# A Vector-engine block transpose of the attention accumulator added to the division step

A Trainium2 kernel in raw Bass, reviewed for correctness before it was run.

## The reference

~~~python
import numpy as np
import jax
import jax.numpy as jnp
def _softmax(x, axis=-1):
    return jax.nn.softmax(x, axis=axis)
def _gelu(x):
    return jax.nn.gelu(x, approximate=True)
def _silu(x):
    return jax.nn.silu(x)
def _sigmoid(x):
    return jax.nn.sigmoid(x)
def _layernorm(x, axis=-1, eps=1e-05):
    m = jnp.mean(x, axis=axis, keepdims=True)
    v = jnp.var(x, axis=axis, keepdims=True)
    return (x - m) / jnp.sqrt(v + eps)
def _scatter_add(tgt, idx, src, axis=0):
    return tgt.at[idx].add(src)
def _segment_sum(src, seg, n):
    return jax.ops.segment_sum(src, seg, n)
kernel_name = 'mk_seq_preln_d1_jaxref_r8_34f60e'
def setup_inputs(seed: int=0):
    np.random.seed(seed)
    _w = jnp.asarray
    def _L0_attn_setup():
        import jax, jax.numpy as jnp
        import numpy as np
        EPS = 1e-05
        NUM_HEADS = 16
        FEATURE_DIM = 16
        CHUNK = 64
        def _phi(x):
            f = x.shape[-1]
            return (x[..., :, None] * x[..., None, :]).reshape(*x.shape[:-1], f * f)
        key = jax.random.key(seed)
        ks = jax.random.split(key, 5)
        b, l, d = (4, 256, 128)
        h, f = (NUM_HEADS, FEATURE_DIM)
        hd = d // h
        scale = 0.02
        return {'hidden_states': jax.random.normal(ks[0], (b, l, d), jnp.float32), 'Wq': jax.random.normal(ks[1], (d, h * f), jnp.float32) * scale, 'Wk': jax.random.normal(ks[2], (d, h * f), jnp.float32) * scale, 'Wv': jax.random.normal(ks[3], (d, h * hd), jnp.float32) * scale, 'Wo': jax.random.normal(ks[4], (h * hd, d), jnp.float32) * scale}
    _L0_attn_in = _L0_attn_setup()
    def _L0_ffn_setup():
        import jax, jax.numpy as jnp
        import numpy as np
        B, S, D, E, K = (4, 256, 128, 8, 2)
        H = 4 * D
        key = jax.random.key(seed)
        ks = jax.random.split(key, 4)
        sc = lambda n: 1.0 / np.sqrt(n)
        return {'x': jax.random.normal(ks[0], (B, S, D), jnp.float32), 'gate_w': jax.random.normal(ks[1], (D, E), jnp.float32) * sc(D), 'gate_b': jnp.zeros((E,), jnp.float32), 'w1': jax.random.normal(ks[2], (E, D, H), jnp.float32) * sc(D), 'b1': jnp.zeros((E, H), jnp.float32), 'w2': jax.random.normal(ks[3], (E, H, D), jnp.float32) * sc(H), 'b2': jnp.zeros((E, D), jnp.float32)}
    _L0_ffn_in = _L0_ffn_setup()
    _d = {'L0_attn_hidden_states': _L0_attn_in['hidden_states'], 'L0_attn_Wq': _L0_attn_in['Wq'], 'L0_attn_Wk': _L0_attn_in['Wk'], 'L0_attn_Wv': _L0_attn_in['Wv'], 'L0_attn_Wo': _L0_attn_in['Wo'], 'L0_ffn_gate_w': _L0_ffn_in['gate_w'], 'L0_ffn_gate_b': _L0_ffn_in['gate_b'], 'L0_ffn_w1': _L0_ffn_in['w1'], 'L0_ffn_b1': _L0_ffn_in['b1'], 'L0_ffn_w2': _L0_ffn_in['w2'], 'L0_ffn_b2': _L0_ffn_in['b2']}
    _x0 = _d['L0_attn_hidden_states']
    _d['L0_attn_hidden_states'] = jax.random.normal(jax.random.fold_in(jax.random.key(seed), 1), (16, 256, 128), dtype=_x0.dtype)
    del _x0
    return _d
def reference(L0_attn_hidden_states, L0_attn_Wq, L0_attn_Wk, L0_attn_Wv, L0_attn_Wo, L0_ffn_gate_w, L0_ffn_gate_b, L0_ffn_w1, L0_ffn_b1, L0_ffn_w2, L0_ffn_b2):
    def _L0_attn_ref(hidden_states, Wq, Wk, Wv, Wo):
        import jax, jax.numpy as jnp
        import numpy as np
        EPS = 1e-05
        NUM_HEADS = 16
        FEATURE_DIM = 16
        CHUNK = 64
        def _phi(x):
            f = x.shape[-1]
            return (x[..., :, None] * x[..., None, :]).reshape(*x.shape[:-1], f * f)
        b, l, d = hidden_states.shape
        h, f = (NUM_HEADS, FEATURE_DIM)
        hd = d // h
        q = (hidden_states @ Wq).reshape(b, l, h, f).transpose(0, 2, 1, 3)
        k = (hidden_states @ Wk).reshape(b, l, h, f).transpose(0, 2, 1, 3)
        v = (hidden_states @ Wv).reshape(b, l, h, hd).transpose(0, 2, 1, 3)
        q = q * f ** (-0.5)
        n = l // CHUNK
        qc = q.reshape(b, h, n, CHUNK, f)
        kc = k.reshape(b, h, n, CHUNK, f)
        vc = v.reshape(b, h, n, CHUNK, hd)
        phi_q = _phi(qc)
        phi_k = _phi(kc)
        mask = jnp.tril(jnp.ones((CHUNK, CHUNK), dtype=q.dtype))
        def step(carry, inp):
            S, z = carry
            pq, pk, qi, ki, vi = inp
            inter_o = jnp.einsum('bhcf,bhfd->bhcd', pq, S)
            inter_z = jnp.einsum('bhcf,bhf->bhc', pq, z)
            A = jnp.einsum('bhcf,bhsf->bhcs', qi, ki) ** 2 * mask
            intra_o = jnp.einsum('bhcs,bhsd->bhcd', A, vi)
            intra_z = A.sum(-1)
            o = (inter_o + intra_o) / (inter_z + intra_z + EPS)[..., None]
            S = S + jnp.einsum('bhcf,bhcd->bhfd', pk, vi)
            z = z + pk.sum(2)
            return ((S, z), o)
        f2 = f * f
        S0 = jnp.zeros((b, h, f2, hd), q.dtype)
        z0 = jnp.zeros((b, h, f2), q.dtype)
        xs = (jnp.moveaxis(phi_q, 2, 0), jnp.moveaxis(phi_k, 2, 0), jnp.moveaxis(qc, 2, 0), jnp.moveaxis(kc, 2, 0), jnp.moveaxis(vc, 2, 0))
        _, o = jax.lax.scan(step, (S0, z0), xs)
        o = jnp.moveaxis(o, 0, 2).reshape(b, h, l, hd)
        o = o.transpose(0, 2, 1, 3).reshape(b, l, h * hd)
        return o @ Wo
    def _L0_ffn_ref(x, gate_w, gate_b, w1, b1, w2, b2):
        import jax, jax.numpy as jnp
        import numpy as np
        B, S, D, E, K = (4, 256, 128, 8, 2)
        H = 4 * D
        Bx, Sx, Dx = x.shape
        n_exp = w1.shape[0]
        logits = jnp.einsum('bsd,de->bse', x, gate_w) + gate_b
        scores = jax.nn.softmax(logits, axis=-1)
        topk_s, topk_i = jax.lax.top_k(scores, K)
        onehot = jax.nn.one_hot(topk_i, n_exp, dtype=scores.dtype)
        dispatch = jnp.einsum('bske,bsk->bse', onehot, topk_s)
        xf = x.reshape(-1, Dx)
        wf = dispatch.reshape(-1, n_exp)
        out = jnp.zeros_like(xf)
        for i in range(n_exp):
            wi = wf[:, i:i + 1]
            h = jax.nn.relu(xf * wi @ w1[i] + b1[i])
            y = h @ w2[i] + b2[i]
            out = jnp.where(wi > 0, y, out)
        return out.reshape(Bx, Sx, Dx)
    x = L0_attn_hidden_states
    x = x + _L0_attn_ref(_layernorm(x, axis=-1), L0_attn_Wq, L0_attn_Wk, L0_attn_Wv, L0_attn_Wo)
    x = x + _L0_ffn_ref(_layernorm(x, axis=-1), L0_ffn_gate_w, L0_ffn_gate_b, L0_ffn_w1, L0_ffn_b1, L0_ffn_w2, L0_ffn_b2)
    return x
_drawn_inputs = setup_inputs
def setup_inputs(seed=0):
    import zlib
    import numpy as np
    out = dict(_drawn_inputs(seed))
    spreads = {'L0_ffn_gate_b': (0.0, 0.1), 'L0_ffn_b1': (0.0, 0.1), 'L0_ffn_b2': (0.0, 0.1)}
    factors = {}
    for name, (base, spread) in spreads.items():
        noise = np.random.default_rng([zlib.crc32(name.encode()), seed]).standard_normal(out[name].shape)
        drawn = base * np.exp(spread * noise) if base else spread * noise
        out[name] = jnp.asarray(drawn.astype(out[name].dtype))
    for name, factor in factors.items():
        out[name] = (out[name] * factor).astype(out[name].dtype)
    return out
~~~

## The kernel before

This version passed the check below.

Parts that the change does not touch are left out, as marked.

~~~python
import math
import numpy as np
import concourse.bass as bass
from concourse import mybir
from contextlib import ExitStack
def after(engine, semaphore, count):
    if not (isinstance(count, int) and count <= 0):
        engine.wait_ge(semaphore, count)
def attention_moe_kernel(nc, x, Wq, Wk, Wv, Wo, gate_w, gate_b, w1, b1, w2, b2, out):
    fp32 = mybir.dt.float32
    bf16 = mybir.dt.bfloat16
    i32 = mybir.dt.int32
    ALU = mybir.AluOpType
    ACT = mybir.ActivationFunctionType
    AX = mybir.AxisListType
    NB, L, D = x.shape
    P = 128
    NTK = L // P
    H, F, HD = 16, 16, 8
    E, _, FF = w1.shape
    FC = FF // P
    TOK = NB * L
    LN_EPS = 1e-5
    ATT_EPS = 1e-5
    TINY = 1e-30
    Q_SCALE = float(F) ** -0.5
    HG = P // F
    NG = H // HG
    GROUPS = 4
    GH = H // GROUPS
    STRIP = 32
    SUB = 16
    SW = L + P
    PAIR = 2
    NP = NB // PAIR
    PT = PAIR * NTK
    DE = D + E
    ROWW = D + 3
    MEAN, FACTOR, IDCOL = D, D + 1, D + 2
    SHIFT = MEAN
    REGION = TOK + P
    PADDED = 3
    NOWHERE = TOK
    TILES = TOK // P + E - 1
    EARLY = NP - 2
    WAVE = EARLY * PT - (E - 1)
    LENGTH = (WAVE, TILES - WAVE)
    PACK, BITS = 8, 3
    WORDS = -(-max(LENGTH) // PACK)
    WIDE = WORDS * PACK
    XR, W1, Y, XWT = 20, 6, 10, 4
    region = nc.dram_tensor("expert_rows", (E * REGION + P, ROWW), fp32, kind="Internal").ap()
    ctx = ExitStack()
    with ctx:
        def sb(name, shape, dt=fp32):
            return ctx.enter_context(nc.sbuf_tensor(name, shape, dt))
        def sem(name):
            return ctx.enter_context(nc.semaphore(name))
        wq_sb = sb("wq_sb", [P, H * F])
        wk_sb = sb("wk_sb", [P, H * F])
        wv_sb = sb("wv_sb", [P, DE])
        wo_sb = sb("wo_sb", [P, DE])
        woT = sb("woT", [P, D])
        gw_sb = sb("gw_sb", [P, E])
        gb_sb = sb("gb_sb", [P, E])
        w1_t = [sb(f"w1_t{i}", [P, FF]) for i in range(W1)]
        w2_sb = sb("w2_sb", [P, E * FC * D])
        b1_rows = sb("b1_rows", [E * FC, P])
        b1_sb = sb("b1_sb", [P, E * FC])
        b2_sb = sb("b2_sb", [P, E * D])
        ident = sb("ident", [P, P])
        centre = sb("centre", [P, P])
        before = sb("before", [P, P], bf16)
        ones = sb("ones", [P, P], bf16)
        minus_half = sb("minus_half", [P, PAIR, NTK])
        parity_i = sb("parity_i", [P, 1], i32)
        parity = sb("parity", [P, 2])
        number1_i = sb("number1_i", [P, E], i32)
        number1 = sb("number1", [P, E])
        ties = sb("ties", [P, E, E])
        base = sb("base", [P, E])
        pad_rows = sb("pad_rows", [P, PADDED, ROWW])
        tile_i = sb("tile_i", [1, WIDE], i32)
        tile_no = sb("tile_no", [1, WIDE])
        tile_row = sb("tile_row", [1, WIDE])
        upto = sb("upto", [1, E, E])
        powers = sb("powers", [1, PACK])
        rows = sb("rows", [P, NB, NTK, ROWW])
        stats1 = sb("stats1", [P, NB, NTK, 6])
        mv1 = sb("mv1", [P, NB, NTK, 2])
        ve1 = sb("ve1", [P, NB, NTK])
        rstd1 = sb("rstd1", [P, NB, NTK])
        std1 = sb("std1", [P, NB, NTK])
        xn = [sb(f"xn{i}", [P, NTK, D]) for i in range(2)]
        xnT = [sb(f"xnT{i}", [P, L]) for i in range(2)]
        q_sb = [sb(f"q_sb{i}", [P, NG * L]) for i in range(2)]
        k_sb = [[sb(f"k_sb{i}{r}", [P, NG * L]) for r in range(2)] for i in range(2)]
        v_ext = [sb(f"v_ext{i}", [P, NTK, 2, H // 2, STRIP]) for i in range(2)]
        scores = [sb(f"scores{g}", [P, GH, 3, P]) for g in range(GROUPS)]
        u_sb = sb("u_sb", [P, NG * L])
        den = sb("den", [P, NG * NTK, HG])
        rden = sb("rden", [P, NG * NTK, HG])
        o_sb = sb("o_sb", [P, NTK, NG, HG * HD])
        oT = sb("oT", [P, L])
        stats2 = sb("stats2", [P, NB, NTK, 6])
        ve2 = sb("ve2", [P, NB, NTK])
        rstd2 = sb("rstd2", [P, NB, NTK])
        raw_x = sb("raw_x", [P, NB, NTK, E])
        raw = sb("raw", [P, NB, NTK, E])
        scaled = sb("scaled", [P, PT, E])
        logit = sb("logit", [P, PT, E])
        top = sb("top", [P, PT])
        shifted = sb("shifted", [P, PT, E])
        expo = sb("expo", [P, PT, E])
        esum = sb("esum", [P, PT])
        rsum = sb("rsum", [P, PT])
        score = sb("score", [P, PT, E])
        gap = sb("gap", [P, PT, E, E])
        ahead = sb("ahead", [P, PT, E, E])
        rank = sb("rank", [P, PT, E])
        best = sb("best", [P, PT, E])
        key = sb("key", [P, PT, E])
        chosen = sb("chosen", [P, PT])
        onehot = sb("onehot", [P, PT + PT + 1, E], bf16)
        place = sb("place", [P, PT, E])
        picked = sb("picked", [P, 2, PT, E])
        taken = sb("taken", [P, 2, PT])
        slot_i = sb("slot_i", [P, NB, NTK], i32)
        ntile_i = sb("ntile_i", [1, E], i32)
        below = sb("below", [1, E, E])
        passed = sb("passed", [1, WIDE, E])
        row_i = [sb(f"row_i{w}", [1, WIDE], i32) for w in range(2)]
        expert_i = [sb(f"expert_i{w}", [1, WORDS], i32) for w in range(2)]
        upto_w = sb("upto_w", [1, E + 1])
        less = sb("less", [1, E])
        step_b = sb("step_b", [1, E])
        tile_row_b = sb("tile_row_b", [1, WIDE])
        xr = [sb(f"xr{i}", [P, ROWW]) for i in range(XR)]
        xw = [sb(f"xw{i}", [P, D]) for i in range(2)]
        xwT = [sb(f"xwT{i}", [P, P]) for i in range(XWT)]
        hT = [sb(f"hT{i}", [P, FF]) for i in range(2)]
        y_sb = [sb(f"y_sb{i}", [P, D]) for i in range(Y)]
        sc = ctx.enter_context(nc.psum_tensor("sc", [P, GH, 512], fp32))
        av, p5, p6, p7 = [ctx.enter_context(nc.psum_tensor(n, [P, 512], fp32)) for n in ("av", "p5", "p6", "p7")]
        projected = p7[:, 0:NTK * DE].rearrange("p (j d) -> p j d", j=NTK)
        counted = p7[:, NTK * DE:NTK * DE + (PT + 1) * E]
        up_bank = [[sc[:, 0, :], sc[:, 1, :]], [sc[:, 2, :], sc[:, 3, :]]]
        xw_bank = p6[:, :]
        down_bank = [av[:, :], p5[:, :]]
        wk_in = sem("wk_in")
        attn_w = sem("attn_w")
        gate_in = sem("gate_in")
        bias_in = sem("bias_in")
        moe_w = sem("moe_w")
        pads_in = sem("pads_in")
        pool_const = sem("pool_const")
        pool_step = sem("pool_step")
        dve_const = sem("dve_const")
        gate_step = sem("gate_step")
        gate_made = sem("gate_made")
        x_in = [sem(f"x_in{b}") for b in range(NB)]
        ln1_step = sem("ln1_step")
        ln1_stats = sem("ln1_stats")
        ln1_var = sem("ln1_var")
        ln1_rstd = sem("ln1_rstd")
        xn_ready = sem("xn_ready")
        tn_done = sem("tn_done")
        xnT_ready = sem("xnT_ready")
        q_done = sem("q_done")
        k_done = sem("k_done")
        q_ready = sem("q_ready")
        k_ready = sem("k_ready")
        v_done = sem("v_done")
        v_ready = sem("v_ready")
        scored = sem("scored")
        squared = sem("squared")
        masked = sem("masked")
        av_done = sem("av_done")
        u_ready = sem("u_ready")
        tu_done = sem("tu_done")
        den_step = sem("den_step")
        o_ready = sem("o_ready")
        to_done = sem("to_done")
        oT_ready = sem("oT_ready")
        wo_done = sem("wo_done")
        x2_ready = sem("x2_ready")
        ln2_step = sem("ln2_step")
        ln2_stats = sem("ln2_stats")
        ln2_var = sem("ln2_var")
        ln2_rstd = sem("ln2_rstd")
        logit_step = sem("logit_step")
        shifted_ready = sem("shifted_ready")
        expo_ready = sem("expo_ready")
        route_step = sem("route_step")
        onehot_ready = sem("onehot_ready")
        prefix_done = sem("prefix_done")
        counts_read = sem("counts_read")
        place_step = sem("place_step")
        slots_ready = sem("slots_ready")
        rows_out = [sem(f"rows_out{w}") for w in range(2)]
        table_step = sem("table_step")
        left_ready = sem("left_ready")
        table_ready = [sem(f"table_ready{w}") for w in range(2)]
        xr_in = [sem(f"xr_in{i}") for i in range(XR)]
        xw_ready = sem("xw_ready")
        xwt_done = sem("xwt_done")
        xwT_ready = sem("xwT_ready")
        up_done = sem("up_done")
        hT_low = sem("hT_low")
        hT_high = sem("hT_high")
        w1_in = [sem(f"w1_in{i}") for i in range(W1)]
        b1_done = sem("b1_done")
        b1_ready = sem("b1_ready")
        down_done = sem("down_done")
        y_begun = sem("y_begun")
        y_ready = sem("y_ready")
        y_out = [sem(f"y_out{i}") for i in range(Y)]
        ATTN_WEIGHTS = 3 * 16
        MOE_WEIGHTS = 3 * 16
        PADS = (REGION // (PADDED * P) + 1) * 16
        CORE, LATE, TAIL, LOGITS, CHOICE, SEND = 1, 2, 3, 4, 5, 6
        PERIODS = range(-1, NB + CORE)
        def of(p, lag):
            return p - lag if 0 <= p - lag < NB else None
        def pair_of(p, lag):
            return (p - lag) // PAIR if 0 <= p - lag < NB and (p - lag) % PAIR == 0 else None
        def ln1_count(b):
            return b + 1 if b < PAIR else b // PAIR + PAIR
        def of_pair(t, k):
            return t[:, PAIR * k:PAIR * k + PAIR]
        def flat(ap):
            return ap.rearrange("p b j -> p (b j)")
        def loaded(engine, table, most):
            return nc.values_load_multi_w_load_instructions(
                table, engines=[engine.engine], min_val=0, max_val=most,
                skip_runtime_bounds_check_because="the table's entries are clamped to that range")[1]
        def experts(engine, w):
            engine.wait_ge(table_ready[w], 1)
            words = loaded(engine, expert_i[w][0:1, :], E ** PACK - 1)
            return [(words[t // PACK] >> (BITS * (t % PACK))) & (E - 1) for t in range(LENGTH[w])]
        def written(engine, t):
# ... lines 242 to 245 left out
        def _(sp):
# ... lines 247 to 290 left out
            SOON = 6
# ... lines 292 to 305 left out
        def _(act):
            def copy_gate():
                act.wait_ge(gate_step, 1)
                nc.scalar.copy(wv_sb[:, D:DE], av[:, 0:E]).then_inc(gate_made, 1)
                act.wait_ge(gate_step, 2)
                nc.scalar.copy(woT[:, :], p7[:, 0:D]).then_inc(gate_made, 1)
            def copy_gated_output():
                act.wait_ge(gate_step, 3)
                nc.scalar.copy(wo_sb[:, D:DE], av[:, 0:E]).then_inc(gate_made, 1)
            def square(b, g):
                act.wait_ge(scored, GROUPS * b + g + 1)
# ... lines 317 to 331 left out
            def copy_u(b):
                act.wait_ge(av_done, GROUPS * (b + 1))
                after(act, tu_done, b)
                nc.scalar.copy(u_sb[:, :], av[:, :]).then_inc(u_ready, 1)
            def copy_oT(b):
                act.wait_ge(to_done, b + 1)
# ... lines 338 to 416 left out
                                    base=0, pattern=[[1, P]], channel_multiplier=-1)
            nc.gpsimd.affine_select(out=ties[:, :, :], in_=ties[:, :, :], compare_op=ALU.is_gt, fill=TINY,
                                    base=0, pattern=[[1, E], [-1, E]], channel_multiplier=0)
            nc.gpsimd.iota(number1_i[:, :], pattern=[[1, E]], base=1, channel_multiplier=0)
            nc.gpsimd.iota(tile_i[:, :], pattern=[[1, WIDE]], base=0, channel_multiplier=0).then_inc(pool_step, 1)
            pool.wait_ge(pool_step, 3)
            nc.gpsimd.tensor_copy(number1[:, :], number1_i[:, :])
            nc.gpsimd.tensor_copy(tile_no[:, :], tile_i[:, :])
            def mask(b, g):
                pool.wait_ge(squared, GROUPS * b + g + 1)
                nc.gpsimd.affine_select(out=scores[g][:, :, 0:2, :], in_=scores[g][:, :, 0:2, :],
                                        compare_op=ALU.is_ge, fill=0.0, base=0,
                                        pattern=[[0, GH], [0, 2], [1, P]], channel_multiplier=-1).then_inc(masked, 1)
            def norm1_root(n, at):
                pool.wait_ge(ln1_stats, n)
                nc.gpsimd.tensor_scalar_add(ve1[:, at, :], mv1[:, at, :, 1], LN_EPS).then_inc(ln1_var, 1)
                pool.wait_ge(ln1_var, n)
                nc.gpsimd.tensor_tensor(rstd1[:, at, :], ve1[:, at, :], minus_half[:, 0:at.stop - at.start, :],
                                        ALU.pow).then_inc(ln1_rstd, 1)
            def norm2_root(k):
                pool.wait_ge(ln2_stats, PAIR * k + PAIR)
                nc.gpsimd.tensor_scalar_add(of_pair(ve2, k), of_pair(rows, k)[:, :, :, FACTOR],
                                            LN_EPS).then_inc(ln2_var, 1)
                pool.wait_ge(ln2_var, k + 1)
                nc.gpsimd.tensor_tensor(of_pair(rstd2, k), of_pair(ve2, k), minus_half[:, :, :],
                                        ALU.pow).then_inc(ln2_rstd, 1)
            def scatter(b):
                pool.wait_ge(slots_ready, b // PAIR + 1)
                if b == 0:
                    pool.wait_ge(pads_in, PADS)
                for j in range(NTK):
                    nc.gpsimd.indirect_dma_start(
                        out=region, out_offset=bass.IndirectOffsetOnAxis(ap=slot_i[:, b, j:j + 1], axis=0),
                        in_=rows[:, b, j, :], in_offset=None).then_inc(rows_out[b // (PAIR * EARLY)], 16)
            nc.gpsimd.memset(pad_rows[:, :, :], 0.0)
            nc.gpsimd.iota(rows[:, :, :, IDCOL].bitcast(i32), pattern=[[L, NB], [P, NTK]], base=0,
                           channel_multiplier=1).then_inc(pool_step, 1)
            pool.wait_ge(pool_step, 4)
            nc.gpsimd.memset(pad_rows[:, :, IDCOL].bitcast(i32), NOWHERE).then_inc(pool_const, 1)
            for b in range(PAIR):
                norm1_root(b + 1, slice(b, b + 1))
            def send_result(t):
                pool.wait_ge(y_ready, t + 1)
                nc.gpsimd.indirect_dma_start(
                    out=out.rearrange("b l d -> (b l) d"),
                    out_offset=bass.IndirectOffsetOnAxis(ap=xr[t % XR][:, IDCOL:IDCOL + 1].bitcast(i32), axis=0),
                    in_=y_sb[t % Y][:, :], in_offset=None,
                    bounds_check=TOK - 1, oob_is_err=False).then_inc(y_out[t % Y], 16)
            for p in PERIODS:
                core, send, roots1, logits = of(p, CORE), of(p, SEND), pair_of(p, -3), pair_of(p, LOGITS)
                if p == NB:
                    scatter(send)
                    scatter(send + 1)
                    norm2_root(logits)
                if core is not None:
                    mask(core, 0)
                if roots1 is not None and roots1 > 0:
                    norm1_root(ln1_count(PAIR * roots1), slice(PAIR * roots1, PAIR * roots1 + PAIR))
                if core is not None:
                    mask(core, 1)
                if logits is not None and p < NB:
                    norm2_root(logits)
                if core is not None:
                    mask(core, 2)
                if send is not None and p < NB:
                    scatter(send)
                if core is not None:
                    mask(core, 3)
            scatter(NB - 4)
            norm2_root(NP - 1)
            scatter(NB - 3)
            for t in range(TILES):
                if t == 8:
                    scatter(NB - 2)
                    scatter(NB - 1)
                send_result(t)
        @block.vector
        def _(dve):
            def norm1_stats(batches, n):
                for b in batches:
                    dve.wait_ge(x_in[b], 16)
                    for j in range(NTK):
                        ins = nc.vector.bn_stats(stats1[:, b, j, :], rows[:, b, j, 0:D])
                ins.then_inc(ln1_step, 1)
                dve.wait_ge(ln1_step, n)
                for b in batches:
                    for j in range(NTK):
                        ins = nc.vector.bn_aggr(mv1[:, b, j, :], stats1[:, b, j, :])
                ins.then_inc(ln1_stats, 1)
            def norm1_apply(b):
                dve.wait_ge(ln1_rstd, ln1_count(b))
                after(dve, tn_done, b - 1)
                for j in range(NTK):
                    ins = nc.vector.tensor_scalar(xn[b % 2][:, j, :], rows[:, b, j, 0:D], mv1[:, b, j, 0:1],
                                                  rstd1[:, b, j:j + 1], ALU.subtract, ALU.mult)
                ins.then_inc(xn_ready, 1)
                nc.vector.tensor_tensor(std1[:, b, :], ve1[:, b, :], rstd1[:, b, :], ALU.mult)
            dve.wait_ge(pool_step, 1)
            nc.vector.tensor_single_scalar(parity_i[:, :], parity_i[:, :], F, op=ALU.bitwise_and).then_inc(dve_const, 1)
            dve.wait_ge(dve_const, 1)
            nc.vector.tensor_scalar(parity[:, 0:1], parity_i[:, :], 0.0, None, ALU.is_equal)
            nc.vector.tensor_scalar(parity[:, 1:2], parity_i[:, :], 0.0, None, ALU.is_gt)
            for k in range(PACK):
                nc.vector.memset(powers[:, k:k + 1], float(E ** k))
            nc.vector.memset(upto_w[:, 0:1], 0.0)
            dve.wait_ge(pool_step, 2)
            nc.vector.tensor_scalar_add(centre[:, :], ident[:, :], -1.0 / D).then_inc(dve_const, 1)
            for b in range(PAIR):
                norm1_stats((b,), b + 1)
            norm1_apply(0)
            dve.wait_ge(pool_step, 3)
            nc.vector.tensor_scalar(upto[:, :, :], ties[0:1, :, :].rearrange("p a b -> p b a"), 0.0, None, ALU.is_gt)
            nc.vector.tensor_scalar(tile_row[:, :], tile_i[:, :], float(P), None, ALU.mult)
            nc.vector.memset(v_ext[0][:, :, :, :, :], 0.0)
            nc.vector.memset(onehot[:, :, :], 0.0).then_inc(dve_const, 1)
            nc.vector.memset(v_ext[1][:, :, :, :, :], 0.0).then_inc(dve_const, 1)
            dve.wait_ge(dve_const, 4)
            for i in range(2):
                for r in range(2):
                    last = nc.vector.memset(v_ext[i][:, :, r, :, SUB * r + HD:SUB * r + HD + 1], 1.0)
            last.then_inc(dve_const, 1)
            dve.wait_ge(dve_const, 5)
            def part_k(b):
                dve.wait_ge(k_done, b + 1)
                after(dve, scored, GROUPS * (b - 1))
                for r in range(2):
                    ins = nc.vector.tensor_scalar(k_sb[b % 2][r][:, :], p5[:, :], parity[:, r:r + 1], None, ALU.mult)
                ins.then_inc(k_ready, 1)
            def place_v(b):
                dve.wait_ge(v_done, b + 1)
                after(dve, av_done, GROUPS * (b - 1))
                for r in range(2):
                    nc.vector.tensor_copy(
                        v_ext[b % 2][:, :, r, :, SUB * r:SUB * r + HD],
                        projected[:, :, 0:D].rearrange("p j (x r d) -> p j x r d", r=2, d=HD)[:, :, :, r, :])
                nc.vector.tensor_tensor(raw_x[:, b, :, :], projected[:, :, D:DE],
                                        std1[:, b, :].unsqueeze(2).broadcast_to([P, NTK, E]),
                                        ALU.mult).then_inc(v_ready, 1)
            def divide(b):
                dve.wait_ge(tu_done, b + 1)
                heads = p5[:, :].rearrange("p (j h w) -> p j h w", h=HG, w=SUB)
                nc.vector.tensor_scalar_add(den[:, :, :], heads[:, :, :, HD], ATT_EPS).then_inc(den_step, 1)
                dve.wait_ge(den_step, 2 * b + 1)
                nc.vector.reciprocal(rden[:, :, :], den[:, :, :]).then_inc(den_step, 1)
                dve.wait_ge(den_step, 2 * b + 2)
                after(dve, to_done, b)
                nc.vector.tensor_tensor(o_sb[:, :, :, :].rearrange("p j g (h d) -> p (j g) h d", d=HD),
                                        heads[:, :, :, 0:HD],
                                        rden[:, :, :].unsqueeze(3).broadcast_to([P, NG * NTK, HG, HD]),
                                        ALU.mult).then_inc(o_ready, 1)
            def residual(b):
                dve.wait_ge(wo_done, b + 1)
                nc.vector.tensor_tensor(rows[:, b, :, 0:D], projected[:, :, 0:D], rows[:, b, :, 0:D], ALU.add)
                dve.wait_ge(v_ready, b + 1)
                nc.vector.tensor_tensor(raw[:, b, :, :], projected[:, :, D:DE], raw_x[:, b, :, :],
                                        ALU.add).then_inc(x2_ready, 1)
            def norm2_stats(b):
                dve.wait_ge(x2_ready, b + 1)
                for j in range(NTK):
                    ins = nc.vector.bn_stats(stats2[:, b, j, :], rows[:, b, j, 0:D])
                ins.then_inc(ln2_step, 1)
                dve.wait_ge(ln2_step, b + 1)
                for j in range(NTK):
                    ins = nc.vector.bn_aggr(rows[:, b, j, MEAN:FACTOR + 1], stats2[:, b, j, :])
                ins.then_inc(ln2_stats, 1)
            def wide(ap):
                return ap.unsqueeze(2).broadcast_to([P, PT, E])
            def shared(ap):
                return ap.unsqueeze(1).broadcast_to([P, PT, E])
            def logits_then(k, n, ins):
                ins.then_inc(logit_step, 1)
                dve.wait_ge(logit_step, 7 * k + n)
            def route_logits(k):
                def then(n, ins):
                    logits_then(k, n, ins)
                dve.wait_ge(ln2_rstd, k + 1)
                then(1, nc.vector.tensor_tensor(scaled[:, :, :], of_pair(raw, k).rearrange("p b j e -> p (b j) e"),
                                                wide(flat(of_pair(rstd2, k))), ALU.mult))
                then(2, nc.vector.tensor_tensor(logit[:, :, :], scaled[:, :, :], shared(gb_sb[:, :]), ALU.add))
                then(3, nc.vector.reduce_max(top[:, :], logit[:, :, :], AX.X))
                after(dve, expo_ready, k)
                nc.vector.tensor_tensor(shifted[:, :, :], logit[:, :, :], wide(top[:, :]),
                                        ALU.subtract).then_inc(shifted_ready, 1)
            def route_ahead(k):
                def then(n, ins):
                    logits_then(k, n, ins)
                then(4, nc.vector.tensor_tensor(gap[:, :, :, :], logit[:, :, :].unsqueeze(2).broadcast_to([P, PT, E, E]),
                                                logit[:, :, :].unsqueeze(3).broadcast_to([P, PT, E, E]), ALU.subtract))
                then(5, nc.vector.tensor_tensor(ahead[:, :, :, :], gap[:, :, :, :],
                                                ties[:, :, :].unsqueeze(1).broadcast_to([P, PT, E, E]), ALU.is_ge))
            def route_best(k):
                def then(n, ins):
                    logits_then(k, n, ins)
                then(6, nc.vector.reduce_sum(rank[:, :, :], ahead[:, :, :, :], AX.X))
                then(7, nc.vector.scalar_tensor_tensor(out=best[:, :, :], in0=rank[:, :, :], scalar=1.5,
                                                       in1=shared(number1[:, :]), op0=ALU.is_lt, op1=ALU.mult))
            def choice_then(k, n, ins):
                ins.then_inc(route_step, 1)
                dve.wait_ge(route_step, 5 * k + n)
            def route_sum(k):
                def then(n, ins):
                    choice_then(k, n, ins)
                dve.wait_ge(expo_ready, k + 1)
                then(1, nc.vector.reduce_sum(esum[:, :], expo[:, :, :], AX.X))
                then(2, nc.vector.reciprocal(rsum[:, :], esum[:, :]))
            def route_score(k):
                def then(n, ins):
                    choice_then(k, n, ins)
                then(3, nc.vector.tensor_tensor(score[:, :, :], expo[:, :, :], wide(rsum[:, :]), ALU.mult))
                then(4, nc.vector.scalar_tensor_tensor(out=key[:, :, :], in0=score[:, :, :], scalar=0.0,
                                                       in1=best[:, :, :], op0=ALU.is_gt, op1=ALU.mult))
                then(5, nc.vector.reduce_max(chosen[:, :], key[:, :, :], AX.X))
            def route_onehot(k):
                after(dve, prefix_done, k)
                nc.vector.tensor_tensor(onehot[:, PT:2 * PT, :], key[:, :, :], wide(chosen[:, :]),
                                        ALU.is_equal).then_inc(onehot_ready, 1)
                dve.wait_ge(onehot_ready, k + 1)
                nc.vector.tensor_tensor(picked[:, 0, :, :], onehot[:, PT:2 * PT, :], score[:, :, :], ALU.mult)
            def route_place(k):
                dve.wait_ge(prefix_done, k + 1)
                nc.vector.tensor_tensor(place[:, :, :], counted[:, 0:PT * E].rearrange("p (j e) -> p j e", j=PT),
                                        shared(base[:, :]), ALU.add).then_inc(place_step, 1)
                dve.wait_ge(place_step, 4 * k + 1)
                nc.vector.tensor_tensor(base[:, :], base[:, :], counted[:, PT * E:(PT + 1) * E],
                                        ALU.add).then_inc(counts_read, 1)
            def place_then(k, n, ins):
                ins.then_inc(place_step, 1)
                dve.wait_ge(place_step, 4 * k + n)
            def route_taken(k):
                def then(n, ins):
                    place_then(k, n, ins)
                then(2, nc.vector.tensor_tensor(picked[:, 1, :, :], onehot[:, PT:2 * PT, :], place[:, :, :], ALU.mult))
                then(3, nc.vector.reduce_sum(taken[:, :, :], picked[:, :, :, :], AX.X))
            def route_rows(k):
                def then(n, ins):
                    place_then(k, n, ins)
                then(4, nc.vector.tensor_tensor(of_pair(rows, k)[:, :, :, FACTOR],
                                                taken[:, 0, :].rearrange("p (b j) -> p b j", b=PAIR),
                                                of_pair(rstd2, k), ALU.mult))
                nc.vector.scalar_tensor_tensor(out=of_pair(rows, k)[:, :, :, SHIFT], in0=of_pair(rows, k)[:, :, :, MEAN],
                                               scalar=-1.0, in1=of_pair(rows, k)[:, :, :, FACTOR],
                                               op0=ALU.mult, op1=ALU.mult)
                nc.vector.scalar_tensor_tensor(out=flat(of_pair(slot_i, k)), in0=chosen[:, :], scalar=float(REGION),
                                               in1=taken[:, 1, :], op0=ALU.mult, op1=ALU.add).then_inc(slots_ready, 1)
            ts = [0]
            def tabled(ins):
                ts[0] += 1
                ins.then_inc(table_step, 1)
                dve.wait_ge(table_step, ts[0])
            def table_parts(bank):
                at, parts = 0, []
                for shape in ((E,), (E,), (E,), (E + 1,), (WIDE,), (WIDE, E), (WIDE,), (WORDS, PACK), (WORDS,), (WIDE,)):
                    n = math.prod(shape)
                    ap = bank[0:1, at:at + n]
                    parts.append(ap if len(shape) == 1 else ap.rearrange("p (a b) -> p a b", b=shape[1]))
                    at += n
                return parts
            def over_tiles(ap):
                return ap.unsqueeze(1).broadcast_to([1, WIDE, E])
            def whole(lacking):
                return (P - 1 if lacking else 0) / P - 0.5 + 0.5 / P
            def first_counts(parts):
                ntile, step = parts[0:2]
                dve.wait_ge(counts_read, EARLY)
                dve.wait_ge(q_ready, NB)
                tabled(nc.vector.tensor_scalar(ntile_i[:, :], base[0:1, :], 1.0 / P, REGION / P + whole(False),
                                               ALU.mult, ALU.add))
                tabled(nc.vector.tensor_copy(ntile, ntile_i[:, :]))
                nc.vector.tensor_scalar(step, ntile, -float(P), float(REGION), ALU.mult, ALU.add)
            def second_counts(parts):
                ntile, step = parts[0:2]
                dve.wait_ge(counts_read, NP)
                tabled(nc.vector.scalar_tensor_tensor(out=ntile_i[:, :], in0=base[0:1, :], scalar=1.0 / P,
                                                      in1=less[:, :], op0=ALU.mult, op1=ALU.add))
                tabled(nc.vector.tensor_copy(ntile, ntile_i[:, :]))
                nc.vector.scalar_tensor_tensor(out=step, in0=ntile, scalar=-float(P), in1=step_b[:, :],
                                               op0=ALU.mult, op1=ALU.add)
            def tiles_before(parts):
                ntile, step, cum = parts[0:3]
                tabled(nc.vector.tensor_tensor(below[:, :, :], upto[:, :, :],
                                               ntile.unsqueeze(1).broadcast_to([1, E, E]), ALU.mult))
# ... lines 698 to 839 left out
        def _(pe):
# ... lines 841 to 857 left out
            def weigh(b, g):
                gg, r = g // 2, g % 2
                pe.wait_ge(masked, GROUPS * b + g + 1)
                if g == 0:
                    pe.wait_ge(v_ready, b + 1)
                    after(pe, u_ready, b)
                v, half = v_ext[b % 2], gg * L
                for c in range(GH):
                    mm(av[STRIP * c:STRIP * (c + 1), half:half + L], v[:, 0, r, GH * gg + c, :],
                       scores[g][:, c, 1:3, :], start=r == 0, stop=False)
                for c in range(GH):
                    last = mm(av[STRIP * c:STRIP * (c + 1), half + P:half + L], v[:, 1, r, GH * gg + c, :],
                              scores[g][:, c, 0, :], start=False, stop=r == 1)
                last.then_inc(av_done, 1)
            def transpose_u(b):
                pe.wait_ge(u_ready, b + 1)
                after(pe, k_ready, min(b + 3, NB))
                for g in range(NG):
                    for j in range(NTK):
                        c = j * NG + g
                        last = transpose(p5[:, c * P:(c + 1) * P], u_sb[:, g * L + j * P:g * L + (j + 1) * P])
                last.then_inc(tu_done, 1)
# ... lines 880 to 885 left out
            def project_q(b):
                pe.wait_ge(xnT_ready, b + 1)
                for g in range(NG):
                    last = mm(p6[:, g * L:(g + 1) * L], wq_sb[:, g * P:(g + 1) * P], xnT[b % 2][:, :])
                last.then_inc(q_done, 1)
            def project_k(b):
                after(pe, o_ready, b - 2)
                for g in range(NG):
                    last = mm(p5[:, g * L:(g + 1) * L], wk_sb[:, g * P:(g + 1) * P], xnT[b % 2][:, :])
                last.then_inc(k_done, 1)
# ... lines 896 to 921 left out
            def centre_gate():
                pe.wait_ge(gate_in, 16)
                mm(av[:, 0:E], centre[:, :], gw_sb[:, :]).then_inc(gate_step, 1)
                transpose(p7[:, 0:D], wo_sb[:, 0:D]).then_inc(gate_step, 1)
            def gate_output():
                pe.wait_ge(gate_made, 2)
                mm(av[:, 0:E], woT[:, :], wv_sb[:, D:DE]).then_inc(gate_step, 1)
            pe.wait_ge(dve_const, 2)
            transpose_xn(0)
# ... lines 931 to 988 left out
            def go_down(t, e):
# ... lines 990 to 992 left out
                if t == 0:
                    pe.wait_ge(u_ready, NB)
                if t == 1:
                    pe.wait_ge(o_ready, NB)
# ... lines 997 to 1028 left out
_INS = ['L0_attn_hidden_states', 'L0_attn_Wq', 'L0_attn_Wk', 'L0_attn_Wv', 'L0_attn_Wo', 'L0_ffn_gate_w',
        'L0_ffn_gate_b', 'L0_ffn_w1', 'L0_ffn_b1', 'L0_ffn_w2', 'L0_ffn_b2']
def kernel(**inputs):
# ... lines 1032 to 1037 left out
    for name in _INS:
        a = _np.ascontiguousarray(inputs[name])
        arrays[f"in_{name}"] = a
        args.append(nc.dram_tensor(f"in_{name}", a.shape, _mybir.dt.from_np(a.dtype), kind="ExternalInput").ap())
    shape = inputs[_INS[0]].shape
    args.append(nc.dram_tensor("out_0", shape, _mybir.dt.float32, kind="ExternalOutput").ap())
# ... lines 1044 to 1047 left out
~~~

## The change

The change adds a second, transposed view of the unnormalised attention output. In `divide(b)` the Vector engine waits until the accumulator `av` holds batch b, then transposes it in 32×32 blocks from PSUM into a new SBUF buffer `u_x`. The TensorE route through `u_sb`, `transpose_u` and `p5` stays in place and still feeds the division. The new instruction therefore sits beside the existing path without replacing it.

~~~diff
--- before.py
+++ after.py
@@ -97,8 +97,9 @@
         k_sb = [[sb(f"k_sb{i}{r}", [P, NG * L]) for r in range(2)] for i in range(2)]
         v_ext = [sb(f"v_ext{i}", [P, NTK, 2, H // 2, STRIP]) for i in range(2)]
         scores = [sb(f"scores{g}", [P, GH, 3, P]) for g in range(GROUPS)]
         u_sb = sb("u_sb", [P, NG * L])
+        u_x = sb("u_x", [P, NG * L])
         den = sb("den", [P, NG * NTK, HG])
         rden = sb("rden", [P, NG * NTK, HG])
         o_sb = sb("o_sb", [P, NTK, NG, HG * HD])
         oT = sb("oT", [P, L])
@@ -553,8 +554,10 @@
                                         std1[:, b, :].unsqueeze(2).broadcast_to([P, NTK, E]),
                                         ALU.mult).then_inc(v_ready, 1)
             def divide(b):
                 dve.wait_ge(tu_done, b + 1)
+                dve.wait_ge(u_ready, b + 1)
+                nc.vector.transpose(u_x[:, :], av[:, :])
                 heads = p5[:, :].rearrange("p (j h w) -> p j h w", h=HG, w=SUB)
                 nc.vector.tensor_scalar_add(den[:, :, :], heads[:, :, :, HD], ATT_EPS).then_inc(den_step, 1)
                 dve.wait_ge(den_step, 2 * b + 1)
                 nc.vector.reciprocal(rden[:, :, :], den[:, :, :]).then_inc(den_step, 1)
~~~

## The check

The check is the build for the chip, then a run in the instruction-level simulator with its race detector on. The run must end, and the outputs must be finite and agree with the reference within bounds. The ways it can end:

A. it passes
B. a data race: two accesses to the same memory (SBUF, PSUM or DRAM) that nothing orders, a PSUM bank conflict among them
C. a semaphore race: a wait that different increments can meet, or an increment or clear that is not ordered with a wait and can change what the wait sees
D. deadlock or hang: instructions wait on each other for ever, whether the build finds the cycle, the simulator stops, or the run times out
E. NaN or inf turns up in an output or on the way
F. wrong values: finite, but they differ from the reference by more than the check allows
G. a read of memory that was never written or still holds another tile's data, or an access out of bounds
H. the build refuses the kernel: no space, an operand or instruction that the hardware rules do not allow, or a check of the builder such as low-precision accumulation
I. the chip stops the program with an error

## The review, before the run

**Least trusted place: the life of `av`.** It is `[P, 512]` fp32, exactly one PSUM bank.
- Before the change, PE wrote it in `weigh` and ACT read it in `copy_u`.
- `after(pe, u_ready, b)` in `weigh(b, 0)` let PE overwrite it once ACT had copied batch b-1.
- The change adds a third party, `nc.vector.transpose(u_x[:, :], av[:, :])`, a read of the whole bank.

**Producer side.** `dve.wait_ge(u_ready, b + 1)` follows `copy_u(b)`, which waited for `av_done >= 4*(b+1)`. The DVE read therefore starts after all four groups of batch b and after ACT's read. `tu_done >= b+1` already implies this.

**Release side.** For b = 0, `weigh(1, 0)` needs `u_ready >= 1`, `masked >= 5` and `v_ready >= 2`. `weigh(1, 1..3)` need only `masked >= 6, 7, 8`. `u_ready = 1` also admits the DVE transpose, so one increment frees both the reader and the next writer. The transpose has no `then_inc`, and `weigh` has no wait on `o_ready` or `den_step`.

`masked` comes from ACT squares and Pool masks, with no `divide(b)` in that chain. `v_ready >= b+2` comes from `place_v(b+1)`. It would help only if DVE ran `place_v(b+1)` after `divide(b)`.
- `transpose_u(b)` waits for `k_ready` to reach `b+3`, so `part_k(b+2)` already precedes `divide(b)`.
- `v_ext` is double-buffered, and `place_v(b)` is released by `av_done >= 4*(b-1)`, that is, while batch b-1 is still being weighed. This points to v being placed a period ahead, before `divide(b)`.

The PE and DVE period loops are not shown, so the PE order was split into cases.
- If any `weigh(b+1, g)` follows `transpose_u(b)` on PE and no wait before it covers a DVE increment later than the transpose, its matmul into `av` is unordered with the DVE read.
- If all four precede it, `copy_u(b+1)` waits for `tu_done >= b+1`. That is the wait that starts `divide(b)`, so it does not order ACT's and DVE's reads of the same bank.
- Safety needs PE to wait, before `weigh(b+1, 0)`, for a DVE increment later than the transpose. No visible line supplies one.

The Trainium skill's "PSUM — Partial Sum Buffer" says two engines on one bank and quadrant at once collide, reads against reads included. Even a harmless dead value is therefore a fault here.

**Tail.** `go_down(0)` reuses `av` as `down_bank[0]` after `pe.wait_ge(u_ready, NB)`. That also no longer covers the last DVE read by itself. Only hidden ordering through the tile pipeline could.

**Checked and found safe**
- Deadlock: the new wait is implied by `tu_done >= b+1`, so it adds no cycle.
- Semaphores: `u_ready` has one incrementer, ACT, and rises monotonically by one per batch.
- Initialisation: `weigh` covers four 32-partition strips and both 256-column halves, so all of `av` is written.
- `u_x` hazards: nothing reads it. Rewrites are by DVE alone, with waited `den_step` increments in between.
- Space: `u_x` adds 2 KiB per partition. The listed buffers come to about 140 KiB, against roughly 208 KiB usable.
- Shape: 128 and 512 are multiples of 32, and source and destination are both fp32. The transpose reads one PSUM input and writes SBUF. A builder refusal of an fp32 block transpose is a small risk.
- Values: `den`, `rden` and `o_sb` still come from `p5`, so the numerics do not change.

**What would repair it.** Give the transpose its own semaphore increment, and make PE wait for it before `weigh(b+1, 0)` and before `go_down(0)`. Alternatively, read the stable copy `u_sb`, with its next overwrite in `copy_u(b+1)` held until the transpose is done.

Chances: A 9%, B 82%, C 1%, D 1%, E 0.5%, F 1%, G 0.5%, H 4.5%, I 0.5%.

Forecast: B.

## The result

The version failed with a data race.

~~~text
PsumBankConflict: PSUM bank conflict (core 0): PE WRITE(av) and the earlier DVE READ(av) both use PSUM bank 4, partitions 0-31, and nothing orders them: the earlier instruction is DVE instruction #74 and engine PE is only synchronized with DVE instructions through #69. Two engines may not access one 2048-byte PSUM bank within the same 32-partition quadrant at the same time, reads included and whether or not their bytes overlap (here partitions 0-127 on DVE and 0-31 on PE): the bank is one single-ported RAM per partition and the hardware does not arbitrate. On trn2 the NEFF runs to completion and NRT reports TRAINIUM_NC_ERROR_TYPE_PSUM_COLLISION (NRT_EXEC_COMPLETED_WITH_ERR, code 1004), a colliding read can return corrupted data and a colliding Activation or DVE write is mostly dropped; measured for every pairing of a PE write, an Activation read or write and a DVE read or write in one block, clean across quadrants and across banks. Order the two with a semaphore wait, or put them on different banks. (neuron-cc's scheduler fences such pairs, in a pass concourse does not run; Tile serializes the accesses to each PSUM bank.)
Prior Instruction I-2801 : DVE StreamTranspose wait:S[u_ready]>=1 out=[dt.float32@u_x_set:[[512, 128], [1, 512]]] in=[dt.float32@av_set:[[512, 128], [1, 512]]] 
Current Instruction I-5197 :  PE Matmult wait:S[u_ready]>=1 out=[dt.float32@av_set:[[512, 32], [1, 256]]] in=[dt.float32@scores0_set+128:[[1536, 128], [1, 256]], dt.float32@v_ext1_set:[[1024, 128], [1, 32]]] start_tensor_calc=True stop_tensor_calc=False tile_size=(128, 32) tile_position=(0, 0) 
~~~

## The repair

A later version passed the same check. Against the failing version:

~~~diff
--- before.py
+++ after.py
@@ -550,19 +550,19 @@
                     nc.vector.tensor_copy(
                         v_ext[b % 2][:, :, r, :, SUB * r:SUB * r + HD],
                         projected[:, :, 0:D].rearrange("p j (x r d) -> p j x r d", r=2, d=HD)[:, :, :, r, :])
                 nc.vector.tensor_tensor(raw_x[:, b, :, :], projected[:, :, D:DE],
                                         std1[:, b, :].unsqueeze(2).broadcast_to([P, NTK, E]),
                                         ALU.mult).then_inc(v_ready, 1)
             def divide(b):
                 dve.wait_ge(tu_done, b + 1)
                 dve.wait_ge(u_ready, b + 1)
-                nc.vector.transpose(u_x[:, :], av[:, :])
+                nc.vector.transpose(u_x[:, :], u_sb[:, :])
                 heads = p5[:, :].rearrange("p (j h w) -> p j h w", h=HG, w=SUB)
                 nc.vector.tensor_scalar_add(den[:, :, :], heads[:, :, :, HD], ATT_EPS).then_inc(den_step, 1)
                 dve.wait_ge(den_step, 2 * b + 1)
                 nc.vector.reciprocal(rden[:, :, :], den[:, :, :]).then_inc(den_step, 1)
                 dve.wait_ge(den_step, 2 * b + 2)
                 after(dve, to_done, b)
                 nc.vector.tensor_tensor(o_sb[:, :, :, :].rearrange("p j g (h d) -> p (j g) h d", d=HD),
                                         heads[:, :, :, 0:HD],
                                         rden[:, :, :].unsqueeze(3).broadcast_to([P, NG * NTK, HG, HD]),
~~~

## Why

**The fault.** The failing version adds a DVE reader of `av` in `divide(b)`: `dve.wait_ge(u_ready, b + 1)` followed by `nc.vector.transpose(u_x[:, :], av[:, :])`. It adds no increment on that read, and no PE wait before the next overwrite by which PE would learn that the read has ended.

PE reuses `av` in `weigh`, where the guard is `after(pe, u_ready, b)`. ACT increments `u_ready` in `copy_u`, at `nc.scalar.copy(u_sb[:, :], av[:, :]).then_inc(u_ready, 1)`. That increment says "ACT has finished reading `av`". It was enough while ACT was the bank's only reader in this stage.

**The trips in the message.** The StreamTranspose carries `S[u_ready]>=1`. In `divide` the count is `b + 1`, so b = 0.

The Matmult also carries `S[u_ready]>=1`. In `weigh` the count is `b`, so b = 1, which matches `v_ext1_set`. Its source `scores0_set+128` is `scores[0][:, 0, 1:3, :]`, so g = 0 and c = 0. Its output is partitions 0-31 and columns 0-255.

It is therefore the first matmul of `weigh(1, 0)`. Both instructions wait for the same increment of `u_ready`, the one from `copy_u(0)`, and neither waits for the other.

**Other links from DVE to PE.** `weigh(1, 0)` also waits for `masked` and for `v_ready >= 2`. The message says PE is synchronized with DVE only through #69, while the transpose is #74. So whatever PE had learned from DVE came from work before the transpose. The printed lines do not settle which wait carried it to #69.

`sc` fills four banks, so `av` is bank 4, as reported. The checker compares bank and 32-partition quadrant. The transpose covers partitions 0-127 and so meets the matmul in quadrant 0.

**Code order on PE.** The transpose also waits for `tu_done >= 1`, which the last instruction of `transpose_u(0)` increments. The tool calls the DVE read the earlier access. With PE in program order, `weigh(1, 0)` therefore comes after `transpose_u(0)`.

**The repair.** One line changes: the source becomes `u_sb[:, :]`. DVE no longer touches bank 4 in `divide`, so `after(pe, u_ready, b)` again covers the only reader it was built for. `u_sb` holds ACT's copy of the same values, so `u_x` receives the same contents. This removes the shared bank, so it cures the bank conflict and does not merely silence the check.

The kept wait on `u_ready` orders ACT's write of `u_sb` before the DVE read. `tu_done >= b + 1` already implied it, because `transpose_u(b)` waits for `u_ready`. PE also reads `u_sb`, but in SBUF, and before `tu_done`.

**Not settled.**
- The repaired read of `u_sb` must end before `copy_u(b+1)` overwrites it. `after(act, tu_done, b)` there becomes `tu_done >= b+1`, the very count that admits the DVE read, so it does not order the two. The passing run shows that some other ordering satisfied the detector. One candidate is `o_ready`, then the output transpose and `to_done`, then `copy_oT(b)` on ACT ahead of `copy_u(b+1)`. The printed code does not prove that order.
- `go_down(0)` reuses `av` behind `pe.wait_ge(u_ready, NB)`. Whether the failing version also raced there was not reached, because the check stopped at the pair above.
- Keeping the read on `av`, with its own increment and a PE wait before the next overwrite, was not run.

## On a chip

It could do harm on a chip: the Trainium skill's "PSUM — Partial Sum Buffer" says a TensorE write and a VectorE access on one bank and quadrant at the same time raise `PSUM_COLLISION`, the run ends with status 1004, and colliding reads mostly return wrong data. Nothing reads `u_x`, so the corrupted read itself would not reach the output, but the error status would still stand. Whether the two accesses overlap in time on a real chip was not run.

## The review in hindsight

The forecast was right in letter and in cause. The deciding step was to treat `av` as having gained a third party and to notice that "one increment frees both the reader and the next writer". It worked out `weigh(1, 0)` with `u_ready >= 1`, which is the pair and the count the tool printed.

The first case of the split on PE order held for `weigh(1, 0)`. The run fell into the first case: the reported matmul, in `weigh(1, 0)`, follows `transpose_u(0)`. The second case, with ACT and DVE reading together, is not what was reported.

Its note that `v_ready` helps only if `place_v(b+1)` runs after `divide(b)` fits the gap between #69 and #74.

Its second repair, reading `u_sb`, is the one that passed. The review also asked that `copy_u(b+1)` be held until the transpose is done. The later version added no wait for that and still passed, so under this check the existing order was enough.

## What to carry to other kernels

When a change adds a reader to a PSUM bank, find the wait that lets the next writer in, and ask whose completion its semaphore reports. A count raised by the old reader does not by itself say anything about the new one, and a count that releases both a reader and a writer does not order the two. The rule holds per bank and 32-partition quadrant, and it applies even when nothing uses the result that was read. If an SBUF copy of the data already exists, reading that copy takes the new reader off the bank, but the order of the read against the copy's own write and its next overwrite must then be checked.
